# A change to a kernel

A Trainium2 kernel in raw Bass. Each change is traced through the code before it is run; then its result is given, and at the end why.

## The inputs

From the reference program:

~~~python
kernel_name = 'mk_seq_preln_d1_jaxref_r8_afb540'
_drawn_inputs = setup_inputs
def setup_inputs(seed: int=0):
    np.random.seed(seed)
    _w = jnp.asarray
    def _L0_attn_setup():
        import jax, jax.numpy as jnp
        import numpy as np
        DIM = 128
        HEADS = 16
        HEAD_DIM = 64
        key = jax.random.key(seed)
        ks = jax.random.split(key, 6)
        inner = HEADS * HEAD_DIM
        s = 0.02
        return {'x': jax.random.normal(ks[0], (2, 256, DIM), dtype=jnp.float32), 'Wq': jax.random.normal(ks[1], (DIM, inner), dtype=jnp.float32) * s, 'Wk': jax.random.normal(ks[2], (DIM, inner), dtype=jnp.float32) * s, 'Wv': jax.random.normal(ks[3], (DIM, inner), dtype=jnp.float32) * s, 'Wo': jax.random.normal(ks[4], (inner, DIM), dtype=jnp.float32) * s, 'bo': jax.random.normal(ks[5], (DIM,), dtype=jnp.float32) * s}
    _L0_attn_in = _L0_attn_setup()
    def _L0_ffn_setup():
        import jax, jax.numpy as jnp
        import numpy as np
        B, S, D_IN, D_OUT = (16, 512, 128, 128)
        ACT_BITS = 8
        QB = float(2 ** (ACT_BITS - 1) - 1)
        key = jax.random.key(seed)
        k1, k2, k3 = jax.random.split(key, 3)
        x = jax.random.normal(k1, (B, S, D_IN), dtype=jnp.float32)
        ternary_weight = jax.random.randint(k2, (D_OUT, D_IN), 0, 3, dtype=jnp.int32)
        bias = jax.random.normal(k3, (D_OUT,), dtype=jnp.float32)
        act_scale = (jnp.max(jnp.abs(x)) / QB).astype(jnp.float32)
        return {'x': x, 'ternary_weight': ternary_weight, 'bias': bias, 'act_scale': act_scale}
    _L0_ffn_in = _L0_ffn_setup()
    _d = {'L0_attn_x': _L0_attn_in['x'], 'L0_attn_Wq': _L0_attn_in['Wq'], 'L0_attn_Wk': _L0_attn_in['Wk'], 'L0_attn_Wv': _L0_attn_in['Wv'], 'L0_attn_Wo': _L0_attn_in['Wo'], 'L0_attn_bo': _L0_attn_in['bo'], 'L0_ffn_ternary_weight': _L0_ffn_in['ternary_weight'], 'L0_ffn_bias': _L0_ffn_in['bias'], 'L0_ffn_act_scale': _L0_ffn_in['act_scale']}
    _x0 = _d['L0_attn_x']
    _d['L0_attn_x'] = jax.random.normal(jax.random.fold_in(jax.random.key(seed), 1), (1, 2048, 128), dtype=_x0.dtype)
    del _x0
    return _d
def setup_inputs(seed=0):
    import zlib
    import numpy as np
    out = dict(_drawn_inputs(seed))
    spreads = {}
    factors = {'L0_attn_Wq': 8.0,
     'L0_attn_Wk': 8.0,
     'L0_attn_Wv': 4.546,
     'L0_attn_Wo': 4.562,
     'L0_attn_bo': 3.103}
    for name, (base, spread) in spreads.items():
        noise = np.random.default_rng([zlib.crc32(name.encode()), seed]).standard_normal(out[name].shape)
        drawn = base * np.exp(spread * noise) if base else spread * noise
        out[name] = jnp.asarray(drawn.astype(out[name].dtype))
    for name, factor in factors.items():
        out[name] = (out[name] * factor).astype(out[name].dtype)
    return out
~~~

## The kernel

This version passes the check below. Parts that the changes do not touch are left out, as marked.

~~~python
from contextlib import ExitStack
import numpy as np
import concourse.bass as bass
from concourse import mybir
F32 = mybir.dt.float32
F32R = mybir.dt.float32r
I32 = mybir.dt.int32
ALU = mybir.AluOpType
ACT = mybir.ActivationFunctionType
AX = mybir.AxisListType
P = 128
SEQ, DIM = 2048, 128
HEADS, HEAD = 16, 64
PAIRS = HEADS // 2
BLOCK = 512
BLOCKS = SEQ // BLOCK
TILES = SEQ // P
PER_BLOCK = BLOCK // P
UNITS = sum(PER_BLOCK * (b + 1) for b in range(BLOCKS))
ITEMS = 2 * UNITS
AHEAD = 44
RING = 5
FIRST = 8
SPLIT = 31
SHARED = {2, 3}
SMALLEST_N = 256
MASKED = -1e30
LOWEST = -3e38
SCALE = 1.0 / 8.0
EPS = 1e-5
QB = 127.0
ROUND = 1.5 * 2.0 ** 23
HI, LO = 0, 1
A, B = 0, 1
UNIT = [(b, j) for b in range(BLOCKS) for j in range(PER_BLOCK * (b + 1))]
ITEM = [(b, h, r, ch) for b in range(BLOCKS) for h in (A, B) for r in range(PER_BLOCK) for ch in range(b + 1)]
UNIT0 = [UNIT.index((b, 0)) for b in range(BLOCKS)]
ITEM_END = [max(k for k, it in enumerate(ITEM) if it[0] == b) + 1 for b in range(BLOCKS)]
FIRST_EVENTS = {
# ... lines 40 to 44 left out
}
EVENTS = {
    1: ("v", 0, 6), 2: ("sum", -1, 3), 4: ("out", -1, 3), 5: ("k", 1, 0), 6: ("sum", 0, 0), 8: ("shift", 0, 2),
    9: ("k", 1, 1), 10: ("v", 0, 7), 11: ("q", 1, 0), 12: ("out", 0, 0), 13: ("q", 1, 1), 14: ("sum", 0, 1),
    16: ("v", 1, 0), 17: ("k", 1, 2), 18: ("out", 0, 1), 19: ("shift", 0, 3), 20: ("v", 1, 1), 21: ("q", 1, 2),
    22: ("v", 1, 2), 24: ("v", 1, 3), 25: ("k", 1, 3), 26: ("sum", 0, 2), 28: ("v", 1, 4),
    29: ("q", 1, 3), 30: ("out", 0, 2), 31: ("shift", 1, 0), 32: ("shift", 1, 1), 33: ("v", 1, 5),
}
LAST_EVENTS = {
    27: ("qturn", 0, 0), 28: ("prod", 0, 0), 34: ("qturn", 0, 1), 36: ("prod", 0, 1), 46: ("qturn", 0, 2),
    48: ("prod", 0, 2), 49: ("qturn", 0, 3), 50: ("prod", 0, 3),
}
LAST_ROOTS = {18: (0,), 26: (1,), 34: (2,), 45: (3,)}
LAST_WORK = {
    16: ("measure", 0), 19: ("invert", 0), 21: ("measure", 1), 22: ("round", 0), 24: ("clip", 0), 27: ("invert", 1),
    29: ("round", 1), 31: ("clip", 1), 32: ("measure", 2), 35: ("invert", 2), 37: ("round", 2), 39: ("clip", 2),
    45: ("measure", 3), 46: ("invert", 3), 47: ("round", 3), 48: ("clip", 3),
}
LAST_HELP = {
    20: ("normalise", 0), 23: ("probe", 0), 28: ("normalise", 1), 30: ("probe", 1), 36: ("normalise", 2),
    38: ("probe", 2), 46: ("normalise", 3), 47: ("probe", 3),
}
PER_PAIR = {"k": BLOCKS, "q": BLOCKS, "v": TILES // 4, "shift": BLOCKS, "sum": BLOCKS, "out": BLOCKS,
            "qturn": 0, "prod": 0}
EVENT_KINDS = tuple(PER_PAIR)
BEFORE = [
    ("ln", 0), ("split", 0), ("stats", 1), ("turn", 0), ("stats", 2), ("k", 0), ("roots", 1), ("q", 0), ("v", 0),
    ("end", "k", 0), ("norm", 1), ("end", "q", 0), ("turn", 1), ("v", 1), ("k", 1), ("tw", 0), ("items", 0, 4),
    ("warm", 0), ("q", 1), ("items", 4, 8), ("end", "k", 1), ("turn", 2), ("shift", 0), ("end", "q", 1),
    ("turn", 3), ("k", 2), ("items", 8, 10), ("q", 2), ("items", 10, 12), ("end", "k", 2), ("unit", 0),
    ("items", 12, 14), ("v", 2), ("end", "q", 2), ("items", 14, 16), ("unit", 1), ("items", 16, 18), ("values", 0),
    ("items", 18, 20), ("v", 3), ("items", 20, 22), ("unit", 2), ("items", 22, 24), ("values", 1),
    ("items", 24, 26), ("shift", 1), ("unit", 3), ("items", 26, 28), ("k", 3), ("items", 28, 30), ("values", 2),
# ... lines 78 to 83 left out
EARLY_ITEMS = list(range(8))
FIRST_BANK = {("k", 0): "max_0", ("q", 0): "max_1", ("k", 1): "st_1b", ("q", 1): "o", ("q", 2): "o"}
BESIDE = [e for e in BEFORE if FIRST_BANK.get(e) == "o"]
POOL_HELPS = [e for e in BEFORE if e in [(kind, c) for kind in "kq" for c in range(2, BLOCKS)]]
class Pair:
    def __init__(self, index):
        self.index = index
    def __add__(self, n):
        return Pair(self.index + n)
    @property
    def parity(self):
        return self.index % 2
    @property
    def exists(self):
        return 0 <= self.index < PAIRS
    @property
    def is_first(self):
        return self.index == 0
    @property
    def is_last(self):
        return self.index == PAIRS - 1
    def count(self, per_pair, c):
        value = per_pair * self.index + c
        return value if value > 0 else None
def wait(eng, sem, value):
    if value is not None:
        eng.wait_ge(sem, value)
def at_step(pair, s):
    return (pair + 1, s - UNITS) if s >= UNITS else (pair, s)
def events_at(pair, s):
    now, u = at_step(pair, s)
    table = FIRST_EVENTS if now.is_first else EVENTS
    if u in table:
        kind, rel, arg = table[u]
        if (now + rel).exists and not (kind == "v" and (now + rel).parity):
            return [(kind, now + rel, arg)]
    if pair.is_last and s in LAST_EVENTS:
        kind, rel, arg = LAST_EVENTS[s]
        return [(kind, pair, arg)]
    return []
def items_at(pair, s):
    now, u = at_step(pair, s)
    found = []
    for k in (2 * u + AHEAD, 2 * u + AHEAD + 1):
        of, k = (now + 1, k - ITEMS) if k >= ITEMS else (now, k)
        if of.exists:
            found.append((of, k))
    return found
def first_column(b, j):
    return P * max(0, j - PER_BLOCK * b)
def build(nc, x, wq, wk, wv, wo, bo, tw, fbias, ascale, out):
    with ExitStack() as ctx:
        def sb(name, shape, dt=F32):
            return ctx.enter_context(nc.sbuf_tensor(name, shape, dt))
        def ps(name, shape):
            return ctx.enter_context(nc.psum_tensor(name, shape, F32))
        def sem(name):
            return ctx.enter_context(nc.semaphore(name))
        x_sb = sb("x_sb", [P, TILES, DIM])
# ... lines 143 to 146 left out
        wo_sb = [sb(f"wo_{i}", [P, DIM]) for i in range(2)]
# ... lines 148 to 152 left out
        probs = [sb(f"probs_{i}", [P, 2, BLOCK]) for i in range(RING)]
        acc = [sb(f"acc_{i}", [P, 2, BLOCK]) for i in range(2)]
# ... lines 155 to 158 left out
        o_raw = sb("o_raw", [P, BLOCK])
        o_norm = sb("o_norm", [P, BLOCK])
        rec = sb("rec", [P, BLOCK // 32])
        recip = sb("recip", [P, BLOCK])
        yT = sb("yT", [P, SEQ])
        ident = sb("ident", [P, P])
        mask_qk = sb("mask_qk", [P, P])
        ones = sb("ones", [P, HEAD])
# ... lines 167 to 178 left out
        st_ps = [ps(f"st_{i}", [P, 2, BLOCK]) for i in range(2)]
        max_ps = [ps(f"max_{i}", [P, BLOCK]) for i in range(2)]
        o_ps = ps("o_ps", [P, BLOCK])
        misc = ps("misc", [P, BLOCK])
# ... lines 183 to 206 left out
        filled = {k: sem(f"filled_{k}") for k in PER_PAIR}
        drained = {k: sem(f"drained_{k}") for k in PER_PAIR}
# ... lines 209 to 215 left out
        probs_done = sem("probs_done")
        diagonal_done = sem("diagonal_done")
        values_done = sem("values_done")
        acc_shared = sem("acc_shared")
        acc_pool = sem("acc_pool")
        o_copied = sem("o_copied")
# ... lines 222 to 230 left out
        ACC_POOL = [PER_BLOCK * (b + 1) - 1 for b in range(BLOCKS)]
        ACC_POOL0 = [sum(ACC_POOL[:b]) for b in range(BLOCKS)]
        ACC_POOL_PAIR = sum(ACC_POOL)
        QY_DMAS = 16 * 4
        def is_shared(pair, b):
            return b in SHARED or (pair.is_last and b == BLOCKS - 1)
        def shared_count(pair, b, n):
            blocks = [c for c in sorted(SHARED) if c < b]
            return pair.count(sum(ACC_POOL[c] for c in SHARED), sum(ACC_POOL[c] for c in blocks) + n)
        def acc_ready(eng, pair, b):
            if is_shared(pair, b):
                wait(eng, acc_shared, shared_count(pair, b, ACC_POOL[b]))
            wait(eng, acc_pool, pair.count(ACC_POOL_PAIR, ACC_POOL0[b] + ACC_POOL[b]))
        def wait_probs(eng, pair, u):
            b, j = UNIT[u]
            if j < PER_BLOCK * b:
                wait(eng, probs_done, pair.count(UNITS, u + 1))
            else:
                wait(eng, diagonal_done, pair.count(TILES, j + 1))
        def probs_summed(eng, pair, u):
            b, j = UNIT[u]
            if is_shared(pair, b):
                wait(eng, acc_shared, shared_count(pair, b, max(j, 1)))
            wait(eng, acc_pool, pair.count(ACC_POOL_PAIR, ACC_POOL0[b] + max(j, 1)))
        def normalise(eng, ts):
            for t in ts:
                ins = eng.tensor_scalar(xn[:, t, :], x_sb[:, t, :], mean_var[:, t, 0:1], inv[:, t:t + 1],
                                        ALU.subtract, ALU.mult)
            return ins
        def split_weights(eng, pair):
            wait(eng, wraw_in, pair.count(40, 40 if pair.parity else 48))
            wait(eng, filled["q"], pair.count(BLOCKS, 0))
            if not pair.parity:
                wait(eng, filled["v"], pair.count(TILES // 4, 0))
            n = slice(0, 2) if pair.parity else slice(0, 4)
            eng.tensor_copy(w_split[:, HI, n, :], w_raw[:, n, :]).then_inc(w_hi, 1)
            wait(eng, w_hi, pair.count(1, 1))
            eng.tensor_tensor(w_split[:, LO, n, :], w_raw[:, n, :], w_split[:, HI, n, :].bitcast(F32),
                              ALU.subtract).then_inc(w_done, 1)
        def lows(kind, pair, arg):
            at = slice(BLOCK * arg, BLOCK * (arg + 1))
            his = (kx if kind == "k" else qx)[pair.parity]
            to = ky[pair.parity] if kind == "k" else his
            a, b = (slice(0, HEAD), slice(HEAD, P)) if kind == "k" else (slice(HEAD, P), slice(0, HEAD))
            return ((to[A][a, at], his[A][0:HEAD, at].bitcast(F32), slice(0, HEAD)),
                    (to[B][b, at], his[B][HEAD:P, at].bitcast(F32), slice(HEAD, P)))
        def unit_before(pair, u, n):
            return (pair, u - n) if u >= n else (pair + -1, u - n + UNITS)
        def prev_event(pair, s):
            for t in range(s - 1, s - 1 - UNITS, -1):
                got = events_at(pair, t) if t >= 0 else events_at(pair + -1, t + UNITS)
                if got and got[0][0] not in ("qturn", "prod"):
                    return got[0]
        def before_prev(n):
            for e in reversed(BEFORE[:n]):
                if e[0] in EVENT_KINDS and FIRST_BANK.get(e) == FIRST_BANK.get(BEFORE[n]):
                    return e[0], Pair(0), e[1]
        def bank(kind, pair, arg):
            named = {"max_0": max_ps[0], "max_1": max_ps[1], "st_1b": st_ps[1][:, 1, :], "o": o_ps}
            return named[FIRST_BANK[kind, arg]] if pair.is_first and (kind, arg) in FIRST_BANK else misc
        def last_bank(kind, arg):
            if kind == "out":
                return o_ps if arg == BLOCKS - 1 else misc
            return max_ps[("qturn", "prod").index(kind)]
        def spare(e):
            n = POOL_HELPS.index(e)
            return yT[:, BLOCK * n:BLOCK * (n + 1)]
        def helped_tiles(b):
            return range(PER_BLOCK * b + (2 if b == BLOCKS - 1 else 0), PER_BLOCK * (b + 1))
        def item_bank(pair, k):
            if pair.is_first and k in EARLY_ITEMS:
                return (max_ps[0], max_ps[1], st_ps[0][:, 0, :], st_ps[0][:, 1, :])[k % 4], 4
            return max_ps[k % 2], 2
        def event_gone(pe, kind, pair, arg):
            if kind == "sum":
                wait(pe, o_scaled, pair.count(BLOCKS, arg + 1))
            elif pair.is_first and (kind, arg) in POOL_HELPS:
                pe.wait_ge(spare_full, POOL_HELPS.index((kind, arg)) + 1)
            else:
                wait(pe, drained[kind], pair.count(PER_PAIR[kind], arg + 1))
        block = ctx.enter_context(nc.Block())
        def all_steps(step):
            for n in range(PAIRS):
                for s in range(FIRST, FIRST + UNITS if n < PAIRS - 1 else max(LAST_EVENTS) + 2):
                    step(Pair(n), s)
        @block.sync
        def _(sp):
            def load_qkv(pair):
                for n, w in enumerate((wq, wk)):
                    sp.dma_start(w_raw[:, n, :], w.rearrange("k (n c) -> k n c", c=P)[:, pair.index, :]
                                 ).then_inc(wraw_in, 16)
                if not pair.parity:
                    sp.dma_start(w_raw[:, 2:4, :].rearrange("k n c -> k (n c)"),
                                 wv.rearrange("k (n c) -> k n c", c=2 * P)[:, pair.index // 2, :]).then_inc(wraw_in, 16)
            def move_v(pair):
                wait(sp, values_done, pair.count(UNITS, UNIT0[BLOCKS - 1] + 1))
                sp.dma_start(v_sb[1][:, :, :], xn[:, :, :]).then_inc(v_moved, 16)
            def load_wo(pair):
                sp.dma_start(wo_sb[pair.parity][:, :], wo.rearrange("(n p) d -> p n d", p=P)[:, pair.index, :]
                             ).then_inc(wo_in[pair.parity], 16)
            def double_k(pair, c):
                wait(sp, hi_done["k"], pair.count(2 * BLOCKS, 2 * c + 2))
                at = slice(BLOCK * c, BLOCK * (c + 1))
                ka, kb = kx[pair.parity]
                sp.dma_start(ka[HEAD:P, at].bitcast(F32), ka[0:HEAD, at].bitcast(F32)).then_inc(k_twice[c], 16)
                sp.dma_start(kb[0:HEAD, at].bitcast(F32), kb[HEAD:P, at].bitcast(F32)).then_inc(k_twice[c], 16)
# ... lines 337 to 392 left out
        def _(pe):
            def project(kind, pair, c):
                n = "qk".index(kind)
                at = slice(BLOCK * c, BLOCK * (c + 1))
                if c == 0:
                    wait(pe, w_done, pair.count(1, 1))
                to = bank(kind, pair, c)
                pe.matmul(to[:, :], w_split[:, HI, n, :], xT[HI][:, at], start=True, stop=False)
                pe.matmul(to[:, :], w_split[:, HI, n, :], xT[LO][:, at], start=False, stop=False)
                pe.matmul(to[:, :], w_split[:, LO, n, :], xT[HI][:, at], start=False, stop=True
                          ).then_inc(filled[kind], 1)
            def project_v(pair, n):
                if n == 0:
                    wait(pe, w_done, pair.count(1, 1))
                for half in range(2):
                    at = slice(P * (2 * n + half), P * (2 * n + half + 1))
                    to = misc[:, 2 * P * half:2 * P * (half + 1)]
                    w_hi2, w_lo2 = (w_split[:, part, 2:4, :].rearrange("p n c -> p (n c)") for part in (HI, LO))
                    pe.matmul(to, xT[HI][:, at], w_hi2, start=True, stop=False, skip_group_check=True)
                    pe.matmul(to, xT[HI][:, at], w_lo2, start=False, stop=False, skip_group_check=True)
                    mm = pe.matmul(to, xT[LO][:, at], w_hi2, start=False, stop=True, skip_group_check=True)
                mm.then_inc(filled["v"], 1)
            def event(kind, pair, arg, before):
                if kind in ("qturn", "prod"):
                    pe.wait_ge(max_taken, PAIRS * ITEMS)
                    wait(pe, drained[kind], arg or None)
                    if kind == "prod":
                        pe.wait_ge(drained["qturn"], arg + 1)
                elif before and not (kind == "out" and pair.is_last and arg == BLOCKS - 1):
                    event_gone(pe, *before)
                if kind in ("k", "q"):
                    project(kind, pair, arg)
                elif kind == "v":
                    project_v(pair, arg)
                elif kind == "shift":
                    wait(pe, row_max_done, pair.count(BLOCKS, arg + 1))
                    pe.transpose(misc[0:2 * PER_BLOCK, 0:P], row_max[arg % 2][:, :], ident[:, :]
                                 ).then_inc(filled["shift"], 1)
                elif kind == "sum":
                    acc_ready(pe, pair, arg)
                    pe.matmul(misc[0:HEAD, :], ones[:, :], acc[arg % 2][:, A, :], start=True, stop=True)
                    pe.matmul(misc[HEAD:P, :], ones[:, :], acc[arg % 2][:, B, :], start=True, stop=True
                              ).then_inc(filled["sum"], 1)
                elif kind == "out" and pair.is_last:
                    pe.wait_ge(drained["out"], BLOCKS * (PAIRS - 2) + arg + 1)
                    to = last_bank(kind, arg)
                    if arg == BLOCKS - 1:
                        pe.wait_ge(o_copied, BLOCKS * PAIRS)
                    for r in range(PER_BLOCK):
                        at = slice(P * r, P * (r + 1))
                        pe.matmul(to[:, at], yT[:, BLOCK * arg:BLOCK * (arg + 1)][:, at], ident[:, :],
                                  start=(r == 0), stop=False, skip_group_check=True)
                    pe.wait_ge(o_scaled, BLOCKS * (PAIRS - 1) + arg + 1)
                    if arg == 0:
                        wait(pe, wo_in[pair.parity], wo_loads(pair))
                    for r in range(PER_BLOCK):
                        at = slice(P * r, P * (r + 1))
                        mm = pe.matmul(to[:, at], o_norm[:, at], wo_sb[pair.parity][:, :], start=False, stop=True,
                                       skip_group_check=True)
                    mm.then_inc(filled["out"], 1)
                elif kind == "out":
                    wait(pe, o_scaled, pair.count(BLOCKS, arg + 1))
                    if arg == 0:
                        wait(pe, wo_in[pair.parity], wo_loads(pair))
                    pe.matmul(misc[:, :], wo_sb[pair.parity][:, :], o_norm[:, :], start=True, stop=True
                              ).then_inc(filled["out"], 1)
                elif kind == "qturn":
                    pe.wait_ge(quant_done, arg + 1)
                    for r in range(PER_BLOCK):
                        mm = pe.transpose(last_bank(kind, arg)[:, P * r:P * (r + 1)], quant[arg % 2][:, P * r:P * (r + 1)], ident[:, :])
                    mm.then_inc(filled[kind], 1)
                elif kind == "prod":
                    pe.wait_ge(twt_done, 1)
                    for r in range(PER_BLOCK):
                        mm = pe.matmul(last_bank(kind, arg)[:, P * r:P * (r + 1)], quantT[:, P * r:P * (r + 1)], twT[:, :],
                                       start=True, stop=True, skip_group_check=True)
                    mm.then_inc(filled[kind], 1)
            def wo_loads(pair):
                return 16 * (pair.index // 2 + 1)
            def item(pair, k):
                b, h, r, ch = ITEM[k]
                if h == A and r == 0 and ch == 0:
                    wait(pe, drained["q"], pair.count(BLOCKS, b + 1))
                    wait(pe, k_twice[b], pair.count(32, 32))
                to, ago = item_bank(pair, k)
# ... lines 478 to 482 left out
            def scores(pair, u):
                b, j = UNIT[u]
                if j == 0:
                    wait(pe, drained["k"], pair.count(BLOCKS, b + 1))
                    wait(pe, qy_in[b % 2], pair.count(2 * QY_DMAS, (b // 2 + 1) * QY_DMAS))
                of, v = unit_before(pair, u, 2)
# ... lines 489 to 491 left out
                for h in (A, B):
# ... lines 493 to 496 left out
                    mm = pe.matmul(to[:, c0:BLOCK], ky[pair.parity][h][:, keys], qy[b % 2][h][:, c0:BLOCK],
                                   start=False, stop=True, skip_group_check=True)
                mm.then_inc(scores_done, 1)
            def values(pair, u):
                b, j = UNIT[u]
                if j == 0:
                    if not pair.parity:
                        wait(pe, drained["v"], pair.count(TILES // 4, PER_BLOCK // 2 * (b + 1)))
                    elif b == 0:
                        wait(pe, v_moved, pair.count(8, 8))
                    wait(pe, o_copied, pair.count(BLOCKS, b))
                wait_probs(pe, pair, u)
                c0 = first_column(b, j)
                last = j == PER_BLOCK * (b + 1) - 1
                for h in (A, B):
                    mm = pe.matmul(o_ps[HEAD * h:HEAD * (h + 1), c0:BLOCK],
                                   v_sb[pair.parity][:, j, HEAD * h:HEAD * (h + 1)],
                                   probs[u % RING][:, h, c0:BLOCK], start=(j == 0), stop=last,
                                   skip_group_check=True)
                mm.then_inc(values_done, 1)
            pe.wait_ge(consts, 1)
            for n, e in enumerate(BEFORE):
                if e[0] == "turn":
                    c = e[1]
                    pe.wait_ge(xn_done, c + 1)
                    if c == 2:
                        pe.wait_ge(twt_done, 1)
                    elif c == 3:
                        pe.wait_ge(drained["k"], 2)
                    for r in range(PER_BLOCK):
                        mm = pe.transpose(st_ps[c // 2][:, c % 2, P * r:P * (r + 1)], xn[:, PER_BLOCK * c + r, :],
                                          ident[:, :])
                    mm.then_inc(xt_turned, 1)
                elif e[0] == "items":
                    pe.wait_ge(xlo_done, 2)
                    pe.wait_ge(drained["k"], 1)
                    for k in range(e[1], e[2]):
                        item(Pair(0), k)
# ... lines 535 to 551 left out
                elif e[0] == "tw":
                    pe.wait_ge(tw_done, 1)
                    pe.transpose(st_ps[1][:, 0, 0:P], tw_f[:, :], ident[:, :]).then_inc(twt_turned, 1)
            pe.wait_ge(consts, 4)
            def step(pair, s):
# ... lines 557 to 561 left out
                if now.exists:
                    scores(now, u)
                if not u % 2:
                    for of, k in found:
                        item(of, k)
                    for ago in (2, 1):
                        of, v = unit_before(now, u, ago)
                        if of.exists and (now.exists or u == 0):
                            values(of, v)
                for kind, of, arg in events_at(pair, s):
                    event(kind, of, arg, prev_event(pair, s))
            all_steps(step)
        @block.scalar
        def _(act):
            def event(kind, pair, arg):
                at = slice(BLOCK * arg, BLOCK * (arg + 1))
                if kind in ("k", "q"):
                    wait(act, filled[kind], pair.count(BLOCKS, arg + 1))
                    to = (kx if kind == "k" else qx)[pair.parity]
                    x = bank(kind, pair, arg)
                    act.copy(to[A][0:HEAD, at], x[0:HEAD, :]).then_inc(hi_done[kind], 1)
                    act.copy(to[B][HEAD:P, at], x[HEAD:P, :]).then_inc(hi_done[kind], 1)
                elif kind == "v":
                    wait(act, filled["v"], pair.count(TILES // 4, arg + 1))
                    tiles = slice(2 * arg, 2 * arg + 2)
                    both = misc.rearrange("p (t n c) -> p t n c", t=2, n=2)
                    act.copy(v_sb[0][:, tiles, :], both[:, :, 0, :])
                    wait(act, v_moved, pair.count(8, 0))
                    act.copy(xn[:, tiles, :], both[:, :, 1, :]).then_inc(drained["v"], 1)
                elif kind == "shift":
                    wait(act, qy_in[arg % 2], pair.count(2 * QY_DMAS, (arg // 2) * QY_DMAS))
                    wait(act, filled["shift"], pair.count(BLOCKS, arg + 1))
                    act.mul(shift[arg % 2][:, :], misc[0:2 * PER_BLOCK, 0:P], -1.0).then_inc(drained["shift"], 1)
                elif kind == "qturn":
                    act.wait_ge(filled["qturn"], arg + 1)
                    wait(act, filled["prod"], arg or None)
                    act.copy(quantT[:, :], last_bank(kind, arg)[:, :]).then_inc(drained["qturn"], 1)
            def take_root(ts, n):
                act.wait_ge(var_done, n)
                act.activation(root[:, ts], mean_var[:, ts, 1], ACT.Sqrt, bias=eps[:, :], scale=0.25
                               ).then_inc(root_done, 1)
            def help_normalise(b):
                act.wait_ge(inv_done, b + 1)
                for t in helped_tiles(b):
                    ins = act.activation(xn[:, t, :], x_sb[:, t, :], ACT.Identity, bias=drift[:, t:t + 1],
                                         scale=inv[:, t:t + 1])
                ins.then_inc(xn_helped, 1)
            def probe(b):
                act.wait_ge(round_done, b + 1)
                wait(act, quant_done, b or None)
                ts = slice(PER_BLOCK * b, PER_BLOCK * (b + 1))
                act.activation(unclipped[:, :], xn[:, ts, :].rearrange("p t d -> p (t d)"), ACT.Identity,
                               bias=unround[:, :], scale=scale_used[:, :]).then_inc(probe_done, 1)
# ... lines 615 to 624 left out
            def copy_out(pair, b):
                wait(act, values_done, pair.count(UNITS, UNIT0[b] + PER_BLOCK * (b + 1)))
                wait(act, o_scaled, pair.count(BLOCKS, b))
                act.copy(o_raw[:, :], o_ps[:, :]).then_inc(o_copied, 1)
            def unit(now, u):
                for b in range(BLOCKS):
                    of = now if b < BLOCKS - 1 else now + -1
                    if u == (UNIT0[b] + PER_BLOCK * (b + 1) + 1) % UNITS and of.exists:
                        copy_out(of, b)
                if now.exists:
                    exp(now, u)
# ... lines 636 to 673 left out
        def _(dve):
            def event(kind, pair, arg):
                at = slice(BLOCK * arg, BLOCK * (arg + 1))
                if kind in ("k", "q"):
                    for h, (to, hi, rows) in enumerate(lows(kind, pair, arg)):
                        wait(dve, hi_done[kind], pair.count(2 * BLOCKS, 2 * arg + h + 1))
                        ins = dve.tensor_tensor(to, bank(kind, pair, arg)[rows, :], hi, ALU.subtract)
                    ins.then_inc(drained[kind], 1)
                elif kind == "out":
                    wait(dve, filled["out"], pair.count(BLOCKS, arg + 1))
                    if pair.is_last:
                        add_attention(arg)
                    elif pair.index == PAIRS - 2:
                        dve.scalar_tensor_tensor(out=yT[:, at], in0=misc[:, :], scalar=bo_sb, in1=yT[:, at],
                                                 op0=ALU.add, op1=ALU.add).then_inc(drained["out"], 1)
                    else:
                        dve.tensor_tensor(yT[:, at], misc[:, :], yT[:, at], ALU.add).then_inc(drained["out"], 1)
                elif kind == "prod":
                    ts = slice(PER_BLOCK * arg, PER_BLOCK * (arg + 1))
                    dve.wait_ge(filled["prod"], arg + 1)
                    dve.tensor_tensor(xn[:, ts, :], last_bank(kind, arg).rearrange("p (t d) -> p t d", d=DIM), x_sb[:, ts, :],
                                      ALU.add).then_inc(drained["prod"], 1)
            def turn_sums(pair, b):
                wait(dve, filled["sum"], pair.count(BLOCKS, b + 1))
                dve.transpose(recip[:, :], misc[:, :]).then_inc(drained["sum"], 1)
            def invert_sums(pair, b):
                wait(dve, drained["sum"], pair.count(BLOCKS, b + 1))
                dve.reciprocal(rec[:, :], recip[:, 0:BLOCK:32]).then_inc(rec_done, 1)
            def spread_sums(pair, b):
                wait(dve, rec_done, pair.count(BLOCKS, b + 1))
                dve.transpose(misc[:, :], rec[:, :].rearrange("p (s o) -> p s o", o=1).to_broadcast(
                    (P, BLOCK // 32, 32))).then_inc(spread_done, 1)
            def divide(pair, b):
                wait(dve, spread_done, pair.count(BLOCKS, b + 1))
                wait(dve, o_copied, pair.count(BLOCKS, b + 1))
                wait(dve, filled["out"], pair.count(BLOCKS, b))
                dve.tensor_tensor(o_norm[:, :], o_raw[:, :], misc[:, :], ALU.mult).then_inc(o_scaled, 1)
            def item(pair, k):
                b, h, r, ch = ITEM[k]
# ... lines 713 to 723 left out
                                             in1=mask_qk[:, :], scale=1.0, scalar=LOWEST, op0=ALU.add, op1=ALU.max,
                                             accum_out=part_max[:, b, row, b + 1:b + 2]).then_inc(max_taken, 1)
                if k + 1 == ITEM_END[b]:
                    wait(dve, max_taken, pair.count(ITEMS, k + 1))
                    wait(dve, filled["shift"], pair.count(BLOCKS, b - 1))
                    dve.tensor_reduce(row_max[b % 2][:, :], part_max[:, b, :, 0:b + 2], AX.X, ALU.max
                                      ).then_inc(row_max_done, 1)
            def add_up_shared(pair, u):
                b, j = UNIT[u]
                if j == 0:
                    return
                c0 = first_column(b, j)
                to = acc[b % 2][:, B, :]
                wait_probs(dve, pair, u)
                if j == 1:
                    wait(dve, filled["sum"], pair.count(BLOCKS, b - 1))
                    dve.tensor_tensor(to, probs[(u - 1) % RING][:, B, :], probs[u % RING][:, B, :],
                                      ALU.add).then_inc(acc_shared, 1)
                else:
                    wait(dve, acc_shared, shared_count(pair, b, j - 1))
                    dve.tensor_tensor(to[:, c0:BLOCK], to[:, c0:BLOCK], probs[u % RING][:, B, c0:BLOCK],
                                      ALU.add).then_inc(acc_shared, 1)
            def unit(now, u):
                of, v = unit_before(now, u, 1)
                if of.exists and is_shared(of, UNIT[v][0]):
                    add_up_shared(of, v)
            steps = [0]
            def link(ins):
                steps[0] += 1
                ins.then_inc(chain, 1)
                dve.wait_ge(chain, steps[0])
            def add_stats(ts):
                for t in ts:
                    ins = dve.bn_stats(stats[:, t, :], x_sb[:, t, :])
                link(ins)
            def aggregate(ts):
                for t in ts:
                    ins = dve.bn_aggr(mean_var[:, t, :], stats[:, t, :])
                ins.then_inc(var_done, 1)
            def measure(ts):
                add_stats(ts)
                aggregate(ts)
# ... lines 766 to 774 left out
            def block_tiles(b):
                return range(PER_BLOCK * b, PER_BLOCK * (b + 1))
            def add_attention(b):
                ts = block_tiles(b)
                x2 = x_sb[:, ts.start:ts.stop, :]
                dve.tensor_tensor(x2, last_bank("out", b).rearrange("p (t d) -> p t d", d=DIM), x2, ALU.add
                                  ).then_inc(drained["out"], 1)
            def measure_again(b):
                dve.wait_ge(drained["out"], BLOCKS * (PAIRS - 1) + b + 1)
                measure(block_tiles(b))
                if b == BLOCKS - 1:
                    clear_quant(b)
            def invert_again(b):
                for n, bs in enumerate(bs for t, bs in sorted(LAST_ROOTS.items())):
                    if bs[0] == b:
                        ts = slice(PER_BLOCK * b, PER_BLOCK * (bs[-1] + 1))
                        invert_roots(range(ts.start, ts.stop), 2 + n + 1)
                        dve.scalar_tensor_tensor(out=drift[:, ts], in0=mean_var[:, ts, 0], scalar=-1.0,
                                                 in1=inv[:, ts], op0=ALU.mult, op1=ALU.mult
                                                 ).then_inc(inv_done, len(bs))
            def clear_quant(b):
                if b >= 2:
                    dve.wait_ge(filled["qturn"], b - 1)
                dve.wait_ge(w_done, PAIRS)
                dve.memset(quant[b % 2][:, :], 0.0)
            def round_off(b):
                ts = block_tiles(b)
                own = [t for t in ts if t not in helped_tiles(b)]
                def added(ts):
                    x = xn[:, ts[0]:ts[-1] + 1, :].rearrange("p t d -> p (t d)")
                    return dve.tensor_scalar(x, x, per_scale[:, :], ROUND, ALU.mult, ALU.add)
                if own:
                    link(normalise(dve, own))
                    added(own)
                else:
                    clear_quant(b)
                dve.wait_ge(xn_helped, b + 1)
                added(helped_tiles(b)).then_inc(round_done, 1)
                dve.wait_ge(round_done, b + 1)
            def clip(b):
                ts = block_tiles(b)
                xq = xn[:, ts.start:ts.stop, :].rearrange("p t d -> p (t d)")
                link(dve.tensor_scalar(clipped[:, :], xq, ROUND, QB, ALU.subtract, ALU.min))
                link(dve.tensor_scalar(clipped[:, :], clipped[:, :], -QB, scale_used[:, :], ALU.max, ALU.mult))
                link(dve.tensor_scalar(clipped[:, :], clipped[:, :], 1e4, -1e4, ALU.min, ALU.max))
                number = unclipped[:, :].bitcast(I32)
                dve.wait_ge(probe_done, b + 1)
                link(dve.tensor_tensor(number, unclipped[:, :], unclipped[:, :], ALU.is_equal))
                dve.copy_predicated(quant[b % 2][:, :], number, clipped[:, :]).then_inc(quant_done, 1)
                x2 = x_sb[:, ts.start:ts.stop, :]
                bias = fbias_sb[:, :].rearrange("p (o d) -> p o d", o=1).to_broadcast((P, PER_BLOCK, DIM))
                link(dve.tensor_tensor(x2, x2, bias, ALU.add))
            dve.memset(eps[:, :], EPS / 4)
            dve.memset(ones[:, :], 1.0)
            link(dve.memset(part_max[:, :, :, :], LOWEST))
            dve.memset(warm[:, :], 0.0).then_inc(dconsts, 1)
            for e in BEFORE:
                if e[0] == "ln" and e[1] == 0:
                    dve.wait_ge(x_in[0], 16)
# ... lines 834 to 891 left out
                    work, b = LAST_WORK.get(s, (None, None))
                    if work == "measure":
                        measure_again(b)
                    elif work == "invert":
                        invert_again(b)
                    elif work == "round":
                        round_off(b)
                    elif work == "clip":
                        clip(b)
            all_steps(step)
        @block.gpsimd
        def _(pool):
            did = [0]
            def link(ins):
                did[0] += 1
                ins.then_inc(pool_chain, 1)
                pool.wait_ge(pool_chain, did[0])
            link(pool.memset(ident[:, :], 0.0))
            pool.affine_select(out=ident[:, :], in_=ident[:, :], compare_op=ALU.not_equal, fill=1.0, base=0,
# ... lines 911 to 916 left out
            def constant_rows(i):
                link(pool.memset(qy[i][A][HEAD:P, :].bitcast(F32), 0.0))
                link(pool.memset(qy[i][B][0:HEAD, :].bitcast(F32), 0.0))
                link(pool.memset(ky[i][A][HEAD:P, :].bitcast(F32), 1.0))
                pool.memset(ky[i][B][0:HEAD, :].bitcast(F32), 1.0).then_inc(consts, 1)
            pool.wait_ge(w_done, 1)
            constant_rows(0)
# ... lines 924 to 926 left out
            link(pool.tensor_copy(tw_f[:, :], tw_i[:, :]))
            pool.tensor_scalar(tw_f[:, :], tw_f[:, :], -1.0, None, ALU.add).then_inc(tw_done, 1)
            pool.wait_ge(tw_done, 1)
            for c in range(2, BLOCKS):
# ... lines 931 to 936 left out
            def mask_diagonal(pair, u):
                b, j = UNIT[u]
                if j < PER_BLOCK * b:
                    return
                tile = probs[u % RING][:, :, first_column(b, j):first_column(b, j) + P]
                wait(pool, probs_done, pair.count(UNITS, u + 1))
                wait(pool, diagonal_done, pair.count(TILES, j))
                pool.affine_select(out=tile, in_=tile, compare_op=ALU.is_ge, fill=0.0, base=0,
                                   pattern=[[0, 2], [1, P]], channel_multiplier=-1).then_inc(diagonal_done, 1)
            def add_up(pair, u):
                b, j = UNIT[u]
                if j == 0:
                    return
                c0 = first_column(b, j)
                n = ACC_POOL0[b] + j
                wait_probs(pool, pair, u)
                heads = slice(A, B) if is_shared(pair, b) else slice(A, B + 1)
                to = acc[b % 2][:, heads, :]
                if j == 1:
                    wait(pool, filled["sum"], pair.count(BLOCKS, b - 1))
                    if c0:
                        pool.tensor_tensor(to[:, :, 0:c0], probs[(u - 1) % RING][:, heads, 0:c0],
                                           ones[:, 0:1].rearrange("p (h n) -> p h n", h=1).to_broadcast((P, 2, c0)),
                                           ALU.mult)
                    pool.tensor_tensor(to[:, :, c0:BLOCK], probs[(u - 1) % RING][:, heads, c0:BLOCK],
                                       probs[u % RING][:, heads, c0:BLOCK], ALU.add).then_inc(acc_pool, 1)
                else:
                    wait(pool, acc_pool, pair.count(ACC_POOL_PAIR, n - 1))
                    pool.tensor_tensor(to[:, :, c0:BLOCK], to[:, :, c0:BLOCK], probs[u % RING][:, heads, c0:BLOCK],
                                       ALU.add).then_inc(acc_pool, 1)
            for n, e in enumerate(BEFORE):
                if e[0] == "unit":
# ... lines 969 to 987 left out
            def step(pair, s):
                now, u = at_step(pair, s)
                if now.exists:
                    mask_diagonal(now, u)
                    add_up(now, u)
                if u == SPLIT and (now + 2).exists:
                    split_weights(pool, now + 2)
            all_steps(step)
_INS = ["L0_attn_x", "L0_attn_Wq", "L0_attn_Wk", "L0_attn_Wv", "L0_attn_Wo", "L0_attn_bo",
        "L0_ffn_ternary_weight", "L0_ffn_bias", "L0_ffn_act_scale"]
def kernel(**inputs):
# ... lines 999 to 1002 left out
    for name in _INS:
# ... lines 1004 to 1007 left out
        args.append(nc.dram_tensor(f"in_{name}", a.shape, mybir.dt.from_np(a.dtype), kind="ExternalInput").ap())
    args.append(nc.dram_tensor("out", (1, SEQ, DIM), F32, kind="ExternalOutput").ap())
# ... lines 1010 to 1012 left out
~~~

## The check

Each version is built for the chip and then run in the instruction-level simulator with its race detector on. The run must end, and the outputs must be finite and agree with the reference within bounds. A version can fail by a data race, a semaphore race, a deadlock, NaN or inf, wrong values, a read of memory that it has not written, or a refusal by the build. The simulator fills memory that was never written with NaN and refuses most reads of bytes that still belong to an earlier tile.

## Change 1, to the kernel above

~~~diff
--- before.py
+++ after.py
@@ -51,21 +51,24 @@
     29: ("q", 1, 3), 30: ("out", 0, 2), 31: ("shift", 1, 0), 32: ("shift", 1, 1), 33: ("v", 1, 5),
 }
 LAST_EVENTS = {
-    27: ("qturn", 0, 0), 28: ("prod", 0, 0), 34: ("qturn", 0, 1), 36: ("prod", 0, 1), 46: ("qturn", 0, 2),
-    48: ("prod", 0, 2), 49: ("qturn", 0, 3), 50: ("prod", 0, 3),
+    27: ("qturn", 0, 0), 28: ("prod", 0, 0), 34: ("xturn", 0, 3), 35: ("qturn", 0, 1), 36: ("prod", 0, 1),
+    41: ("heads", 0, 3), 42: ("qturn", 0, 2), 48: ("prod", 0, 2), 49: ("qturn", 0, 3),
+    50: ("prod", 0, 3),
 }
+LAST_ADDED = PER_BLOCK * BLOCKS - 3
 LAST_ROOTS = {18: (0,), 26: (1,), 34: (2,), 45: (3,)}
 LAST_WORK = {
     16: ("measure", 0), 19: ("invert", 0), 21: ("measure", 1), 22: ("round", 0), 24: ("clip", 0), 27: ("invert", 1),
-    29: ("round", 1), 31: ("clip", 1), 32: ("measure", 2), 35: ("invert", 2), 37: ("round", 2), 39: ("clip", 2),
-    45: ("measure", 3), 46: ("invert", 3), 47: ("round", 3), 48: ("clip", 3),
+    29: ("round", 1), 31: ("measure", 2), 32: ("clip", 1), 35: ("invert", 2), 37: ("round", 2), 39: ("clip", 2),
+    43: ("measure", 3), 45: ("bias", 2), 46: ("invert", 3), 47: ("round", 3), 48: ("clip", 3),
 }
 LAST_HELP = {
     20: ("normalise", 0), 23: ("probe", 0), 28: ("normalise", 1), 30: ("probe", 1), 36: ("normalise", 2),
     38: ("probe", 2), 46: ("normalise", 3), 47: ("probe", 3),
 }
 PER_PAIR = {"k": BLOCKS, "q": BLOCKS, "v": TILES // 4, "shift": BLOCKS, "sum": BLOCKS, "out": BLOCKS,
-            "qturn": 0, "prod": 0}
+            "qturn": 0, "prod": 0, "xturn": 0, "sums": 0, "heads": 0}
+AT_THE_END = ("qturn", "prod", "heads")
 EVENT_KINDS = tuple(PER_PAIR)
 BEFORE = [
     ("ln", 0), ("split", 0), ("stats", 1), ("turn", 0), ("stats", 2), ("k", 0), ("roots", 1), ("q", 0), ("v", 0),
@@ -115,7 +118,9 @@
     table = FIRST_EVENTS if now.is_first else EVENTS
     if u in table:
         kind, rel, arg = table[u]
-        if (now + rel).exists and not (kind == "v" and (now + rel).parity):
+        of = now + rel
+        at_the_end = of.is_last and arg == BLOCKS - 1 and kind in ("sum", "out")
+        if of.exists and not (kind == "v" and of.parity) and not at_the_end:
             return [(kind, now + rel, arg)]
     if pair.is_last and s in LAST_EVENTS:
         kind, rel, arg = LAST_EVENTS[s]
@@ -241,6 +246,15 @@
             if is_shared(pair, b):
                 wait(eng, acc_shared, shared_count(pair, b, ACC_POOL[b]))
             wait(eng, acc_pool, pair.count(ACC_POOL_PAIR, ACC_POOL0[b] + ACC_POOL[b]))
+        def head_banks():
+            return ((st_ps[1][:, 0, :], A, (0, 1)), (st_ps[1][:, 1, :], B, (0, 1)), (st_ps[0][:, 1, :], A, (2, 3)),
+                    (o_ps, B, (2, 3)))
+        def added_up(pair, u):
+            b, j = UNIT[u]
+            return j > 0 and not (pair.is_last and b == BLOCKS - 1 and j > LAST_ADDED)
+        def acc_ready_to(eng, pair, j):
+            wait(eng, acc_shared, shared_count(pair, BLOCKS - 1, j))
+            wait(eng, acc_pool, pair.count(ACC_POOL_PAIR, ACC_POOL0[BLOCKS - 1] + j))
         def wait_probs(eng, pair, u):
             b, j = UNIT[u]
             if j < PER_BLOCK * b:
@@ -279,7 +293,7 @@
         def prev_event(pair, s):
             for t in range(s - 1, s - 1 - UNITS, -1):
                 got = events_at(pair, t) if t >= 0 else events_at(pair + -1, t + UNITS)
-                if got and got[0][0] not in ("qturn", "prod"):
+                if got and got[0][0] not in AT_THE_END:
                     return got[0]
         def before_prev(n):
             for e in reversed(BEFORE[:n]):
@@ -290,7 +304,7 @@
             return named[FIRST_BANK[kind, arg]] if pair.is_first and (kind, arg) in FIRST_BANK else misc
         def last_bank(kind, arg):
             if kind == "out":
-                return o_ps if arg == BLOCKS - 1 else misc
+                return misc
             return max_ps[("qturn", "prod").index(kind)]
         def spare(e):
             n = POOL_HELPS.index(e)
@@ -413,12 +427,23 @@
                     mm = pe.matmul(to, xT[LO][:, at], w_hi2, start=False, stop=True, skip_group_check=True)
                 mm.then_inc(filled["v"], 1)
             def event(kind, pair, arg, before):
+                if kind == "heads":
+                    pe.wait_ge(o_copied, BLOCKS * PAIRS)
+                    pe.wait_ge(probs_done, UNITS * PAIRS)
+                    for to, h, rs in head_banks():
+                        rows = slice(HEAD * h, HEAD * (h + 1))
+                        for r in rs:
+                            at = slice(P * r, P * (r + 1))
+                            mm = pe.matmul(to[:, at], o_raw[rows, at], wo_sb[pair.parity][rows, :], start=True,
+                                           stop=True, skip_group_check=True)
+                        mm.then_inc(filled["heads"], 1)
+                    return
                 if kind in ("qturn", "prod"):
                     pe.wait_ge(max_taken, PAIRS * ITEMS)
                     wait(pe, drained[kind], arg or None)
                     if kind == "prod":
                         pe.wait_ge(drained["qturn"], arg + 1)
-                elif before and not (kind == "out" and pair.is_last and arg == BLOCKS - 1):
+                elif before:
                     event_gone(pe, *before)
                 if kind in ("k", "q"):
                     project(kind, pair, arg)
@@ -436,8 +461,6 @@
                 elif kind == "out" and pair.is_last:
                     pe.wait_ge(drained["out"], BLOCKS * (PAIRS - 2) + arg + 1)
                     to = last_bank(kind, arg)
-                    if arg == BLOCKS - 1:
-                        pe.wait_ge(o_copied, BLOCKS * PAIRS)
                     for r in range(PER_BLOCK):
                         at = slice(P * r, P * (r + 1))
                         pe.matmul(to[:, at], yT[:, BLOCK * arg:BLOCK * (arg + 1)][:, at], ident[:, :],
@@ -456,6 +479,12 @@
                         wait(pe, wo_in[pair.parity], wo_loads(pair))
                     pe.matmul(misc[:, :], wo_sb[pair.parity][:, :], o_norm[:, :], start=True, stop=True
                               ).then_inc(filled["out"], 1)
+                elif kind == "xturn":
+                    pe.wait_ge(drained["out"], BLOCKS * (PAIRS - 1))
+                    for r in range(PER_BLOCK):
+                        at = slice(P * r, P * (r + 1))
+                        mm = pe.transpose(misc[:, at], yT[:, BLOCK * arg:BLOCK * (arg + 1)][:, at], ident[:, :])
+                    mm.then_inc(filled["xturn"], 1)
                 elif kind == "qturn":
                     pe.wait_ge(quant_done, arg + 1)
                     for r in range(PER_BLOCK):
@@ -514,6 +543,25 @@
                                    probs[u % RING][:, h, c0:BLOCK], start=(j == 0), stop=last,
                                    skip_group_check=True)
                 mm.then_inc(values_done, 1)
+            def end_sums(pair, part):
+                first, b = UNIT0[BLOCKS - 1], BLOCKS - 1
+                if part == 0:
+                    acc_ready_to(pe, pair, LAST_ADDED)
+                    pe.wait_ge(probs_done, UNITS * PAIRS - 1)
+                    for r in range(PER_BLOCK):
+                        for h in (A, B):
+                            pe.matmul(st_ps[0][:, 0, PER_BLOCK * h + r:PER_BLOCK * h + r + 1],
+                                      acc[b % 2][:, h, P * r:P * (r + 1)], ones[:, 0:1], start=(r == 0 and h == A),
+                                      stop=False, skip_group_check=True)
+                j = LAST_ADDED + 1 + part
+                wait_probs(pe, pair, first + j)
+                for r in range(j - PER_BLOCK * b, PER_BLOCK):
+                    for h in (A, B):
+                        mm = pe.matmul(st_ps[0][:, 0, PER_BLOCK * h + r:PER_BLOCK * h + r + 1],
+                                       probs[(first + j) % RING][:, h, P * r:P * (r + 1)], ones[:, 0:1], start=False,
+                                       stop=(part == 1), skip_group_check=True)
+                if part == 1:
+                    mm.then_inc(filled["sums"], 1)
             pe.wait_ge(consts, 1)
             for n, e in enumerate(BEFORE):
                 if e[0] == "turn":
@@ -568,6 +616,8 @@
                         of, v = unit_before(now, u, ago)
                         if of.exists and (now.exists or u == 0):
                             values(of, v)
+                            if of.is_last and v >= UNITS - 2:
+                                end_sums(of, v - (UNITS - 2))
                 for kind, of, arg in events_at(pair, s):
                     event(kind, of, arg, prev_event(pair, s))
             all_steps(step)
@@ -688,6 +738,25 @@
                                                  op0=ALU.add, op1=ALU.add).then_inc(drained["out"], 1)
                     else:
                         dve.tensor_tensor(yT[:, at], misc[:, :], yT[:, at], ALU.add).then_inc(drained["out"], 1)
+                elif kind == "xturn":
+                    ts = slice(PER_BLOCK * arg, PER_BLOCK * (arg + 1))
+                    dve.wait_ge(filled["xturn"], 1)
+                    dve.tensor_tensor(x_sb[:, ts, :], misc.rearrange("p (t d) -> p t d", d=DIM), x_sb[:, ts, :], ALU.add
+                                      ).then_inc(drained["xturn"], 1)
+                elif kind == "heads":
+                    dve.wait_ge(filled["sums"], 1)
+                    link(dve.reciprocal(rec[:, 0:2 * PER_BLOCK], st_ps[0][:, 0, 0:2 * PER_BLOCK]))
+                    dve.wait_ge(drained["xturn"], 1)
+                    for n, (bank_of, h, rs) in enumerate(head_banks()):
+                        dve.wait_ge(filled["heads"], n + 1)
+                        for r in rs:
+                            x_t = x_sb[:, PER_BLOCK * arg + r, :]
+                            ins = dve.scalar_tensor_tensor(out=x_t, in0=bank_of[:, P * r:P * (r + 1)],
+                                                           scalar=rec[:, PER_BLOCK * h + r:PER_BLOCK * h + r + 1],
+                                                           in1=x_t, op0=ALU.mult, op1=ALU.add)
+                        if n < 3:
+                            link(ins)
+                    ins.then_inc(drained["out"], 1)
                 elif kind == "prod":
                     ts = slice(PER_BLOCK * arg, PER_BLOCK * (arg + 1))
                     dve.wait_ge(filled["prod"], arg + 1)
@@ -730,7 +799,7 @@
                                       ).then_inc(row_max_done, 1)
             def add_up_shared(pair, u):
                 b, j = UNIT[u]
-                if j == 0:
+                if not added_up(pair, u):
                     return
                 c0 = first_column(b, j)
                 to = acc[b % 2][:, B, :]
@@ -821,6 +890,10 @@
                 dve.wait_ge(probe_done, b + 1)
                 link(dve.tensor_tensor(number, unclipped[:, :], unclipped[:, :], ALU.is_equal))
                 dve.copy_predicated(quant[b % 2][:, :], number, clipped[:, :]).then_inc(quant_done, 1)
+                if b != BLOCKS - 2:
+                    add_bias(b)
+            def add_bias(b):
+                ts = block_tiles(b)
                 x2 = x_sb[:, ts.start:ts.stop, :]
                 bias = fbias_sb[:, :].rearrange("p (o d) -> p o d", o=1).to_broadcast((P, PER_BLOCK, DIM))
                 link(dve.tensor_tensor(x2, x2, bias, ALU.add))
@@ -898,6 +971,8 @@
                         round_off(b)
                     elif work == "clip":
                         clip(b)
+                    elif work == "bias":
+                        add_bias(b)
             all_steps(step)
         @block.gpsimd
         def _(pool):
@@ -945,7 +1020,7 @@
                                    pattern=[[0, 2], [1, P]], channel_multiplier=-1).then_inc(diagonal_done, 1)
             def add_up(pair, u):
                 b, j = UNIT[u]
-                if j == 0:
+                if not added_up(pair, u):
                     return
                 c0 = first_column(b, j)
                 n = ACC_POOL0[b] + j
~~~

### Trace

1. Hunks in order.
   - `LAST_EVENTS`/`LAST_WORK`: adds `xturn` 34 and `heads` 41. Moves qturn 1 to 35, qturn 2 to 42, measure 2 to 31, clip 1 to 32, measure 3 to 43. Adds bias 2 at 45. `LAST_ADDED`=13. Three kinds enter `PER_PAIR`, giving six semaphores; `AT_THE_END` is new.
   - `events_at`: drops `sum` and `out` for the last pair, block 3.
   - Helpers: `head_banks` (st_ps[1] both banks, st_ps[0] bank 1, o_ps), `added_up`, `acc_ready_to`.
   - `prev_event` and `last_bank`: o_ps no longer holds `out` 3.
   - PE: `heads`, `xturn` (misc), `end_sums` (st_ps[0] bank 0); loses an o_copied wait in `out`.
   - DVE: `xturn`, `heads`, `add_bias` split out, a `bias` dispatch. DVE and Pool: skip j=14, 15.

2. Do the new events really fire? UNITS=40 and UNIT0=[0,4,12,24]. At s=34, u=34 is absent from `EVENTS`, so xturn fires. At s=41, u=1 is ("k",1,0) for pair 9, which does not exist, so heads fires. At s=42, u=2 is ("sum",-1,3), pair 7 and arg 3; `not at_the_end` rejects it and qturn 2 follows. At s=44 out 3 is gone. s=48, 49 and 50 map to absent pairs. The loop ends at 51 as before. Pair 6's block 3 still runs, since `of.is_last` holds only for pair 7.

3. Is anything left waiting for the suppressed sum? `turn_sums`, `divide` and the rest are called from left-out DVE step lines, so whether they follow `events_at` cannot be seen. In the printed code, o_scaled stops at 31. The last `copy_out` waits `pair.count(BLOCKS, 3)`=31, which block 2's divide supplies. The only printed wait for 32 belonged to the removed `out` 3.

4. xturn's bank. `event(... prev_event)` at s=34 walks back: 33, 32 and 31 belong to pair 8 and are empty, and 30 is out 2. `event_gone` waits drained["out"] >= 7*4+3=31, so misc has been read by `add_attention(2)`. The further wait of 28 covers yT block 3 from pair 6, bias included. Four fp32 transposes fill disjoint columns of one bank with nothing accumulating. No later event writes misc: every later kind is in max_ps, st_ps or o_ps. This closes.

5. DVE xturn adds misc into x_sb tiles 12–15 after filled["xturn"]=1, and increments drained["xturn"]. yT has shape (dim, seq), the transpose gives (seq, dim), and misc viewed as `p (t d)` matches. Values agree.

6. `end_sums` calls: at s=40 `values` takes v=38 then 39, so part is 0 then 1. Does part 0 overwrite scores still being read? It waits probs_done >= 319, which is unit 38 of pair 7 (280+39). By the even/odd use of two st tensors unit 38 would sit in st_ps[0] and 39 in st_ps[1]; the exp and score lines are partly left out. Even/odd stays stable because UNITS is even.

7. Sum contents. `acc_ready_to(…, 13)` asks acc_shared 7*26+11+13 and acc_pool 7*36+21+13. ACC_POOL=[3,7,11,15] and ACC_POOL0[3]=21, so these are exactly the counts after j=13, the last addition under `added_up`. DVE adds j=13 at u=38, Pool at u=37. Part 0 then adds probs[38%5=3] for r=2,3 (j=14) and part 1 probs[39%5=4] for r=3. Each waits diagonal_done 15 or 16 within the pair, so masking is done. Columns below the diagonal start get nothing, as the causal mask needs.

8. PSUM flags in `end_sums`: only r=0, h=A has start. The Trainium skill's PSUM page says such a matmul clears bits for the whole bank and that later ones overwrite where the bit is clear. The other seven columns therefore overwrite first and accumulate afterwards; no second start occurs. Columns r=0..2 never see stop, but last_mm has no effect there, and `values` likewise gives stop only to its last 128 columns. All operands are F32, acc and probs [128,128] stationary, ones [128,1] moving: output [128,1]. Legal.

9. Ring reuse: would an `exp` wait for an addition that no longer happens? The ring is 5, so unit 39 reuses unit 34's slot (j=10), still added. No unit follows 39 in pair 7, and pair 8 does not exist.

10. `heads` on PE: waits o_copied 32 (o_raw written and o_ps free) and probs_done 320 (both st tensors read). The wo_sb[1] load was awaited in out 0 of the same pair. Head A uses rows 0–63 and head B rows 64–127. Could two row tiles write one bank? The PSUM page warns that this collides. The assignments are A: st_ps[1] bank 0; B: st_ps[1] bank 1; A: st_ps[0] bank 1; B: o_ps. No bank takes both. Two starts in one bank touch different columns and nothing accumulates.

11. DVE `heads`: reciprocal reads eight columns after filled["sums"], into rec[:, 0:8] of 16. That bank differs from the one PE fills next. `link` makes rec visible before it is used as a scalar. Each bank is read only after filled["heads"] >= n+1, and PE is by then in another bank. Head B's add on the same x_t follows the `link` after n=0, and again after n=2. rec index 4h+r matches the column index in `end_sums`. The last increment brings drained["out"] to 32, the value `measure_again(3)` waits for.

12. Deadlock order. ACT copies o_ps at step 41, needing values_done from PE step 40. PE heads at 41 needs that copy, and DVE heads needs PE. DVE's waits of step 38 and before do not depend on heads. The old schedule had out 3 at 44 and measure 3 at 45, so DVE handles an event by the next step. Thus heads precedes measure 3 at 43, and out 2 at 30 precedes measure 2 at 31, `LAST_WORK` being last in the step.

13. Moved FFN work. qturn 1 at 35 needs quant_done 2 from clip 1 at 32. qturn 2 at 42 needs quant_done 3 (39); ACT needs filled prod 2 (36). prod 2 is at 48 and qturn 3 at 49. `clear_quant(3)` at 43 waits filled qturn 2, issued at 35. Root 2 at ACT step 34 follows measure 2 at 31.

14. `add_bias(2)` at 45: does prod 2 read x_sb before it? prod 2 issues at 48. Do normalise readers still need the unbiased block? round 2 at 37 waited xn_helped 3. The link lost after `copy_predicated` is followed by links in heads and measure 3 before clip 3 reuses clipped; ACT's probe 3 waits quant_done 3.

15. Weighing. The riskiest new access is heads and sums overwriting st_ps and o_ps, closed by probs_done 319/320 and o_copied 32. The one open item is the unseen dispatch of the sum chain on DVE, which could hang if keyed to fixed steps. No fault stands in the printed lines, so a pass is forecast.

Verdict before the run: it passes the check (chance of passing: 80 in 100).

### Result

The version passed the check. It also gave the right result on a Trainium2 chip.

## Why change 1 passed

A near version failed with a data race:

~~~text
PsumBankConflict: PSUM bank conflict (core 0): DVE READ(st_1) and the earlier PE WRITE(st_1) both use PSUM bank 2, partitions 0-31, and nothing orders them: the earlier instruction is PE instruction #3145 and engine DVE is only synchronized with PE instructions through #3142.
Prior Instruction I-5454 :  PE Matmult out=[dt.float32@st_1_set+384:[[1024, 128], [1, 128]]] in=[dt.float32@wo_1_set:[[128, 64], [1, 128]], dt.float32@o_raw_set+384:[[512, 64], [1, 128]]] start_tensor_calc=True stop_tensor_calc=True tile_size=(64, 128) tile_position=(0, 0)  update:S[filled_heads]++1
[cut]
~~~

From that version to this one (the hunks that bear on the fault; 3 others are left out):

~~~diff
--- before.py
+++ after.py
@@ -248,4 +247,7 @@
                 wait(eng, acc_shared, shared_count(pair, b, ACC_POOL[b]))
             wait(eng, acc_pool, pair.count(ACC_POOL_PAIR, ACC_POOL0[b] + ACC_POOL[b]))
+        def head_banks():
+            return ((st_ps[1][:, 0, :], A, (0, 1)), (st_ps[1][:, 1, :], B, (0, 1)), (st_ps[0][:, 1, :], A, (2, 3)),
+                    (o_ps, B, (2, 3)))
         def added_up(pair, u):
             b, j = UNIT[u]
@@ -429,10 +431,11 @@
                     pe.wait_ge(o_copied, BLOCKS * PAIRS)
                     pe.wait_ge(probs_done, UNITS * PAIRS)
-                    for h in (A, B):
+                    for to, h, rs in head_banks():
                         rows = slice(HEAD * h, HEAD * (h + 1))
-                        for r in range(PER_BLOCK):
+                        for r in rs:
                             at = slice(P * r, P * (r + 1))
-                            pe.matmul(st_ps[1][:, h, at], o_raw[rows, at], wo_sb[pair.parity][rows, :], start=True,
-                                      stop=True, skip_group_check=True).then_inc(filled["heads"], 1)
+                            mm = pe.matmul(to[:, at], o_raw[rows, at], wo_sb[pair.parity][rows, :], start=True,
+                                           stop=True, skip_group_check=True)
+                        mm.then_inc(filled["heads"], 1)
                     return
                 if kind in ("qturn", "prod"):
@@ -745,15 +748,14 @@
                     link(dve.reciprocal(rec[:, 0:2 * PER_BLOCK], st_ps[0][:, 0, 0:2 * PER_BLOCK]))
                     dve.wait_ge(drained["xturn"], 1)
-                    for h in (A, B):
-                        for r in range(PER_BLOCK):
+                    for n, (bank_of, h, rs) in enumerate(head_banks()):
+                        dve.wait_ge(filled["heads"], n + 1)
+                        for r in rs:
                             x_t = x_sb[:, PER_BLOCK * arg + r, :]
-                            dve.wait_ge(filled["heads"], PER_BLOCK * h + r + 1)
-                            ins = dve.scalar_tensor_tensor(out=x_t, in0=st_ps[1][:, h, P * r:P * (r + 1)],
+                            ins = dve.scalar_tensor_tensor(out=x_t, in0=bank_of[:, P * r:P * (r + 1)],
                                                            scalar=rec[:, PER_BLOCK * h + r:PER_BLOCK * h + r + 1],
                                                            in1=x_t, op0=ALU.mult, op1=ALU.add)
-                        if h == A:
+                        if n < 3:
                             link(ins)
-                        else:
-                            ins.then_inc(drained["out"], 1)
+                    ins.then_inc(drained["out"], 1)
                 elif kind == "prod":
                     ts = slice(PER_BLOCK * arg, PER_BLOCK * (arg + 1))
~~~

The change was most exposed where DVE reads the `heads` products while PE is still writing more of them. In `head_banks()` each of the four entries names a bank of its own: `st_ps[1][:, 0, :]`, `st_ps[1][:, 1, :]`, `st_ps[0][:, 1, :]` and `o_ps`. PE raises `filled["heads"]` once per entry, on the entry's last matmul. DVE runs `dve.wait_ge(filled["heads"], n + 1)` before it reads entry n, so PE has finished with that bank and later matmuls go elsewhere.

The near version wrote `st_ps[1][:, h, at]` for all four r, incremented after each matmul, and let DVE read after `PER_BLOCK * h + r + 1`. Its message shows the result: a DVE read of st_1 in bank 2 against a PE write at `st_1_set+384`, which is r=3 of head A, from `o_raw_set+384`. DVE was synchronised only through PE #3142, while the write is #3145; r=3 is three matmuls after r=0, so the read was likely that of r=0. The columns differ, but the bank is shared.

The rule is in the message, and the Trainium skill's PSUM page agrees: two engines on one bank and quadrant collide even at disjoint columns, so the guard goes by bank.

The trace in hindsight. The forecast was right. Step 11 decided it: "Each bank is read only after filled["heads"] >= n+1, and PE is by then in another bank"; step 10 adds that the row tiles of heads A and B never share a bank. Recounted and sound: 31 and 28 in step 4, 319 and 320 in steps 6 and 10, `LAST_ADDED`=13 with 26, 36, 11 and 21 in step 7, rec index 4h+r in step 11. Step 2 holds one slip: at s=41, u=1 is `("v", 0, 6)` for pair 8, and `("k", 1, 0)` stands at u=5; pair 8 does not exist either, so `heads` still fires. Steps 3, 6 and 12 leaned on left-out lines: the dispatch of the sum chain, the st tensor of unit 38, and DVE's place for events within a step. The pass settles step 3's doubt about a hang, in the simulator and on the chip.

To carry over. When one engine reads PSUM results as another engine produces them, check that each semaphore increment marks the end of writes to a whole bank, not to a column range, before the reader is let in.
